# A change to a kernel

A Trainium2 kernel in raw Bass. Each change is traced through the code before it is run; then its result is given, and at the end why.

## The inputs

The reference program's inputs, by name, type and shape:

~~~text
x: float32 [16, 112, 256]
ctx_1024: float32 [16, 375, 256]
mask_Bx1xSxS2_ff1: float32 [16, 1, 112, 375]
g_xattn: float32 [2]
g_ffn: float32 [2]
L0_xattn_Wq: float32 [256, 1024]
L0_xattn_Wk: float32 [256, 1024]
L0_xattn_Wv: float32 [256, 1024]
L0_xattn_Wo: float32 [1024, 256]
L0_xattn_bo: float32 [256]
L0_ffn_w_gate: float32 [768, 256]
L0_ffn_w_up: float32 [768, 256]
L0_ffn_w_down: float32 [256, 768]
L1_xattn_wq_w: float32 [256, 256]
L1_xattn_wq_b: float32 [256]
L1_xattn_wk_w: float32 [256, 256]
L1_xattn_wk_b: float32 [256]
L1_xattn_wv_w: float32 [256, 256]
L1_xattn_wv_b: float32 [256]
L1_xattn_wo_w: float32 [256, 256]
L1_xattn_wo_b: float32 [256]
L1_ffn_norm_weight: float32 [256]
L1_ffn_router_w: float32 [8, 256]
L1_ffn_sw1: float32 [256, 1024]
L1_ffn_sb1: float32 [1024]
L1_ffn_sw2: float32 [1024, 256]
L1_ffn_sb2: float32 [256]
L1_ffn_ew1: float32 [8, 256, 1024]
L1_ffn_eb1: float32 [8, 1024]
L1_ffn_ew2: float32 [8, 1024, 256]
L1_ffn_eb2: float32 [8, 256]
~~~

## The kernel

This version passes the check below. Parts that the changes do not touch are left out, as marked.

~~~python
import concourse.bass as bass
from concourse import mybir
from contextlib import ExitStack
F32 = mybir.dt.float32
F16 = mybir.dt.float16
U32 = mybir.dt.uint32
I32 = mybir.dt.int32
ALU = mybir.AluOpType
ACT = mybir.ActivationFunctionType
AX = mybir.AxisListType
B, S, D, NC = 16, 112, 256, 375
T = B * S
KD = D // 128
NKV, KV = 3, 125
# ... lines 15 to 21 left out
HC1 = FF1 // 128
E = 8
MAXT = (2 * T + E * 127) // 128
ROW = D + 1 + E
W1N, W2N = KD * FF1, HC1 * D
# ... lines 27 to 32 left out
GW = TG * S
NP = H // 2
WS = 32.0
# ... lines 36 to 38 left out
def wait(eng, sem, n):
    if not (isinstance(n, int) and n <= 0):
        eng.wait_ge(sem, n)
# ... lines 42 to 49 left out
    def sb(name, shape, dt=F32):
        return ctx.enter_context(nc.sbuf_tensor(name, shape, dt))
# ... lines 52 to 64 left out
        sb, ps, sem = make_allocators(nc, ctx)
# ... lines 66 to 80 left out
def norm_phase(nc, tag, x_res, ident32, xh, xl, n_out=None, rms_w=None, quant=None, weights=((), 0), start=None,
               quantiser=None):
    with ExitStack() as ctx:
        sb, ps, sem = make_allocators(nc, ctx)
# ... lines 85 to 109 left out
        def _(sp):
# ... lines 111 to 114 left out
            for i, (src, hi, lo) in enumerate(loads):
                wait(sp, w_lo, i - (SB - 1))
# ... lines 117 to 119 left out
        def _(dve):
# ... lines 121 to 174 left out
            if quantiser is not None:
                quantiser.low(dve)
# ... lines 177 to 188 left out
        def _(act):
            def split(i):
# ... lines 191 to 193 left out
                nc.scalar.activation(st, st, ACT.Copy, scale=WS).then_inc(scaled, 1)
                act.wait_ge(scaled, i + 1)
                nc.scalar.activation(hi, st, ACT.Copy).then_inc(w_hi, 1)
# ... lines 197 to 210 left out
            for j in range(NG * KD):
                g, k = j // KD, j % KD
                act.wait_ge(transposed, j + 1)
                nc.scalar.activation(xh[:, k, g * GW:(g + 1) * GW], tp[:, j % 4, 0:GW],
                                     ACT.Copy).then_inc(hi_done, 1)
            if quantiser is not None:
                quantiser.high(act)
# ... lines 218 to 239 left out
def attention0_phase(nc, A, x_res, xh, xl, ident32, tanh_g, ctx16, start):
    SC = float(DH0) ** -0.5 / (WS * WS)
    PW = 384
    with ExitStack() as ctx:
        sb, ps, sem = make_allocators(nc, ctx)
# ... lines 245 to 301 left out
        def _(sp):
            sp.dma_start(ctx32[:], A["ctxT"][:, :, 0:NC].rearrange("k p n -> p k n")).then_inc(ctx_in, 16)
            sp.dma_start(bo[:], A["L0_xattn_bo"].partition_broadcast(S)).then_inc(bo_in, 16)
            for b in range(B):
# ... lines 306 to 309 left out
                wait(sp, ctx_kept, 16 * b)
# ... lines 311 to 313 left out
        def _(pe):
# ... lines 315 to 342 left out
            def job(name, b):
                i = NUMBER[name, b]
                wait(pe, job_lo, i - 1)
# ... lines 346 to 354 left out
            def scores(g):
                b, p = divmod(g, NP)
                pe.wait_ge(job_lo, max(NUMBER[f"K{p}", b], NUMBER[f"Q{p // 4}", b]) + 1)
                wait(pe, exp_done, 2 * g)
                c = b % 2
                for n, (q, k) in enumerate(((qh, kh), (qh, kl), (ql, kh))):
                    for i in range(2):
                        r = slice(64 * i, 64 * i + 64)
                        mm = nc.tensor.matmul(ps_s[:, i, 0:NC], q[r, c, p, :], k[r, c, p, :],
                                              start=(n == 0), stop=(n == 2))
                        if n == 2:
                            mm.then_inc(scored, 1)
            def transposes(g):
                for i in range(2):
                    pe.wait_ge(exp_done, 2 * g + i + 1)
                    wait(pe, pt_lo, 2 * (g - 1) + i + 1)
                    for t in range(NKV):
                        mm = nc.tensor.transpose(ps_t[:, i, t * S:(t + 1) * S],
                                                 p32[:, g % 2, i, t * KV:t * KV + 128], ident32[0:S, 0:S])
                    mm.then_inc(p_transposed, 1)
            def weighted_values(g):
                b, p = divmod(g, NP)
                for i in range(2):
                    h = 2 * p + i
                    pe.wait_ge(pt_lo, 2 * g + i + 1)
                    if h == 0:
                        pe.wait_ge(job_lo, NUMBER["V02", b] + 1)
                        wait(pe, o_ready, 2 * b - 1)
                    if h == 8:
                        pe.wait_ge(job_lo, NUMBER["V12", b] + 1)
                        wait(pe, o_ready, 2 * b)
# ... lines 386 to 406 left out
        def _(act):
            def high(name, b):
                i = NUMBER[name, b]
                bank, c = i % 2, b % 2
                act.wait_ge(job_done, i + 1)
                if name[0] == "V":
                    h, t = int(name[1]), int(name[2])
                    last = nc.scalar.activation(vh[:, t, h * 512:(h + 1) * 512], ps_j[0:KV, bank, :], ACT.Copy)
                elif name[0] == "K":
                    last = nc.scalar.activation(kh[:, c, int(name[1]), :], ps_j[:, bank, 0:NC], ACT.Copy)
                elif name[0] == "Q":
                    p = 4 * int(name[1])
                    last = nc.scalar.activation(qh[:, c, p:p + 4, 0:S], ps_j[:, bank, 0:4 * S].rearrange(
                        "p (h s) -> p h s", h=4), ACT.Copy)
                else:
                    k = 4 * int(name[2])
                    last = nc.scalar.activation(flat(oth[:, k:k + 4, :]), ps_j[:, bank, 0:4 * S], ACT.Copy)
                last.then_inc(job_hi, 1)
            def exponentials(g):
                for i in range(2):
                    act.wait_ge(max_ready, 2 * g + i + 1)
                    h = 2 * (g % NP) + i
                    nc.scalar.activation(p32[:, g % 2, i, 0:NC], ps_s[0:S, i, 0:NC], ACT.Exp,
                                         bias=nb[:, g % 2, i:i + 1], scale=SC,
                                         accum_out=rsum[:, h:h + 1]).then_inc(exp_done, 1)
            def transposed_high(g):
                for i in range(2):
                    act.wait_ge(p_transposed, 2 * g + i + 1)
                    wait(act, pv_done, 2 * (g - 2) + i + 1)
                    nc.scalar.activation(pt[:, g % 2, i, 0, :, 0:S], ps_t[0:KV, i, 0:NKV * S].rearrange(
                        "p (t s) -> p t s", t=NKV), ACT.Copy).then_inc(pt_hi, 1)
            act.wait_ge(ctx_in, 16)
            nc.scalar.activation(cx[:, 0, 0, :, :], ctx32[:], ACT.Copy).then_inc(ctx_hi, 1)
            act.wait_ge(zeroed, 4)
            for name, b in FIRST:
                high(name, b)
            for g in range(SLOTS):
# ... lines 444 to 446 left out
                for name, b in js[:1]:
                    high(name, b)
                if g < G:
                    exponentials(g)
                for name, b in js[1:]:
                    high(name, b)
# ... lines 453 to 470 left out
        def _(dve):
            link = Chain(dve, chain)
            def low(name, b):
                i = NUMBER[name, b]
                bank, c = i % 2, b % 2
                if name == "W":
                    dve.wait_ge(job_done, i + 1)
                    nc.vector.scalar_tensor_tensor(out=x_res[:, b, :], in0=ps_j[0:S, bank, 0:D], scalar=gate[:],
                                                   in1=x_res[:, b, :], op0=ALU.mult, op1=ALU.add).then_inc(job_lo, 1)
                    return
                dve.wait_ge(job_hi, HI_NUMBER[name, b] + 1)
                if name[0] == "V":
                    h, t = int(name[1]), int(name[2])
                    hc = slice(h * 512, (h + 1) * 512)
                    last = nc.vector.tensor_tensor(vl[:, t, hc], ps_j[0:KV, bank, :], vh[:, t, hc], ALU.subtract)
                elif name[0] == "K":
                    p = int(name[1])
                    last = nc.vector.tensor_tensor(kl[:, c, p, :], ps_j[:, bank, 0:NC], kh[:, c, p, :], ALU.subtract)
                elif name[0] == "Q":
                    p = 4 * int(name[1])
                    last = nc.vector.tensor_tensor(
                        ql[:, c, p:p + 4, 0:S], ps_j[:, bank, 0:4 * S].rearrange("p (h s) -> p h s", h=4),
                        qh[:, c, p:p + 4, 0:S], ALU.subtract)
                else:
                    k = 4 * int(name[2])
                    last = nc.vector.tensor_tensor(flat(otl[:, k:k + 4, :]), ps_j[:, bank, 0:4 * S],
                                                   flat(oth[:, k:k + 4, :]), ALU.subtract)
                last.then_inc(job_lo, 1)
            def maxima(g):
                for i in range(2):
                    dve.wait_ge(scored, 2 * g + i + 1)
                    wait(dve, max_ready, 2 * (g - 1) + i + 1)
# ... lines 503 to 509 left out
            def normalise(g):
                b, half = g // NP, (g % NP) // 4
                hh = slice(8 * half, 8 * half + 8)
                dve.wait_ge(exp_done, 2 * g + 2)
                link(nc.vector.reciprocal(rinv[:, hh], rsum[:, hh]))
                dve.wait_ge(pv_done, 2 * g + 2)
                nc.vector.tensor_tensor(
                    on[:, 512 * half:512 * half + 512].rearrange("p (h d) -> p h d", h=8),
                    ps_o[0:S, half, :].rearrange("p (h d) -> p h d", h=8),
                    rinv[:, hh].unsqueeze(2).to_broadcast([S, 8, DH0]), ALU.mult).then_inc(o_ready, 1)
# ... lines 520 to 523 left out
            link(nc.vector.tensor_scalar(gate[:], tanh_g[0:S, 0:1], 1.0 / (WS * WS), None, ALU.mult))
            dve.wait_ge(zeroed, 4)
            for name, b in FIRST:
                low(name, b)
            dve.wait_ge(bo_added, B)
            for g in range(SLOTS):
# ... lines 530 to 532 left out
                for name, b in js[:1]:
                    low(name, b)
# ... lines 535 to 538 left out
                for name, b in js[1:]:
                    low(name, b)
def feed_forward0_phase(nc, A, x_res, xh, xl, ident32, tanh_g):
    with ExitStack() as ctx:
        sb, ps, sem = make_allocators(nc, ctx)
# ... lines 544 to 558 left out
        names = ("job_done", "copied", "reduced", "mx_part", "mx_all", "chain", "scal", "g_rounded", "g_int",
                 "sig_done", "u_rounded", "t_done", "g2_rounded", "w_done", "o_rounded", "o_split", "down_done",
                 "x_done", "sig_raw", "g2_int", "o_hi")
        (job_done, copied, reduced, mx_part, mx_all, chain, scal, g_rounded, g_int, sig_done, u_rounded, t_done,
         g2_rounded, w_done, o_rounded, o_split, down_done, x_done,
         sig_raw, g2_int, o_hi) = (sem(f"f0_{n}") for n in names)
        NJ = 2 * OC0
        KU = 1.0 / WS
        block = ctx.enter_context(nc.Block())
        @block.tensor
        def _(pe):
            def group(g):
                for j in range(NJ):
                    w, o = (wup, wgt)[j // OC0], j % OC0
                    wait(pe, copied, g * NJ + (j - 5))
                    mm = products(nc, pj[:, j % 6, 0:GW], [
                        (w[:, 0, k, o * 128:(o + 1) * 128], w[:, 1, k, o * 128:(o + 1) * 128],
                         xh[:, k, bass.ds(g * GW, GW)], xl[:, k, bass.ds(g * GW, GW)]) for k in range(KD)])
                    mm.then_inc(job_done, 1)
# ... lines 578 to 580 left out
            for t in range(B):
# ... lines 582 to 586 left out
                mm = products(nc, po[0:S, t % 2, 0:D], [
                    (oh[:, g, o, i * S:(i + 1) * S], ol[:, g, o, i * S:(i + 1) * S],
                     wdn[:, 0, o, :], wdn[:, 1, o, :]) for o in range(OC0)])
                mm.then_inc(down_done, 1)
        def gate_sigmoid(act, o):
# ... lines 592 to 594 left out
            nc.scalar.activation(sg_t[:, o % 2, :], G[:, o, :], ACT.Sigmoid, scale=sc[:, 3:4]).then_inc(sig_raw, 1)
            act.wait_ge(sig_raw, o + 1)
            nc.scalar.activation(sg_t[:, o % 2, :], sg_t[:, o % 2, :], ACT.Identity, bias=m_c[:], scale=UQ
                                 ).then_inc(sig_done, 1)
        @block.scalar
        def _(act):
            with act.Fori(0, NG) as g:
                for j in range(NJ):
                    dst, o = (U, G)[j // OC0], j % OC0
                    act.wait_ge(job_done, g * NJ + (j + 1))
                    nc.scalar.activation(dst[:, o, bass.ds(g * GW, GW)], pj[:, j % 6, 0:GW], ACT.Copy
                                         ).then_inc(copied, 1)
            act.wait_ge(scal, 1)
            for o in range(OC0):
                nc.scalar.activation(G[:, o, :], G[:, o, :], ACT.Identity, bias=m_c[:], scale=sc[:, 2:3]
# ... lines 610 to 614 left out
            for o in range(OC0 + 1):
                if o < OC0:
                    nc.scalar.activation(G[:, o, :], G[:, o, :], ACT.Identity, bias=m_c[:], scale=sc[:, 5:6]
                                         ).then_inc(g2_rounded, 1)
                if o >= 1:
                    act.wait_ge(g2_rounded, o)
                    nc.scalar.activation(G[:, o - 1, :], G[:, o - 1, :], ACT.Identity, bias=m_neg[:]
                                         ).then_inc(g2_int, 1)
            act.wait_ge(scal, 3)
            for g in range(NG):
                cc = slice(g * GW, (g + 1) * GW)
                nc.scalar.activation(G[:, :, cc], G[:, :, cc], ACT.Identity, bias=m_c[:], scale=sc[:, 7:8]
                                     ).then_inc(o_rounded, 1)
                act.wait_ge(o_rounded, g + 1)
                nc.scalar.activation(oh[:, g, :, :], G[:, :, cc], ACT.Identity, bias=m_neg[:]).then_inc(o_hi, 1)
# ... lines 630 to 649 left out
        def add_down(dve, g):
            for t in range(g * TG, (g + 1) * TG):
                dve.wait_ge(down_done, t + 1)
# ... lines 653 to 655 left out
        def _(dve):
# ... lines 657 to 669 left out
            def scale_of(raw_max, unit, scale, inv):
                link(nc.vector.tensor_tensor(sc[:, 15:16], raw_max, unit, ALU.mult))
                link(nc.vector.tensor_scalar(scale, sc[:, 15:16], 1.0 / QMAX, 1e-12, ALU.mult, ALU.max))
                link(nc.vector.reciprocal(sc[:, 14:15], scale))
# ... lines 674 to 711 left out
class WeightQuantiser:
# ... lines 713 to 739 left out
    def spread(self, a, m):
        one = self.per_block(a, m)
        return one.unsqueeze(2).to_broadcast([128, one.shape[1], QBLK])
# ... lines 743 to 748 left out
        link = Chain(dve, self.chain)
# ... lines 750 to 762 left out
    def add_magic(self, act, m):
        act.wait_ge(self.divided, m + 1)
        c = self.cols[m]
        self.nc.scalar.activation(self.q[:, c], self.q[:, c], ACT.Identity, bias=self.magic[:]
# ... lines 767 to 778 left out
    def transpose(self, pe):
        for n, (m, k, c0, srcs) in enumerate(self.groups):
            pe.wait_ge(self.ready, m + 1)
            wait(pe, self.lo_done, n - 3)
            for i, s in enumerate(srcs):
                mm = self.nc.tensor.transpose(self.tp[:, n % 4, i * 128:(i + 1) * 128], self.q[:, s:s + 128],
                                              self.ident32[:])
            mm.then_inc(self.transposed, 1)
    def high(self, act):
        for n, (m, k, c0, srcs) in enumerate(self.groups):
            w = 128 * len(srcs)
            act.wait_ge(self.transposed, n + 1)
            self.nc.scalar.activation(self.out[m][:, 0, k, c0:c0 + w], self.tp[:, n % 4, 0:w], ACT.Copy, scale=WS
                                      ).then_inc(self.hi_done, 1)
    def low(self, dve):
        for n, (m, k, c0, srcs) in enumerate(self.groups):
            w = 128 * len(srcs)
            dve.wait_ge(self.hi_done, n + 1)
            self.nc.vector.scalar_tensor_tensor(out=self.out[m][:, 1, k, c0:c0 + w], in0=self.tp[:, n % 4, 0:w],
                                                scalar=WS, in1=self.out[m][:, 0, k, c0:c0 + w], op0=ALU.mult,
                                                op1=ALU.subtract).then_inc(self.lo_done, 1)
def attention1_phase(nc, A, x_res, xh, xl, ident32, ident16, tanh_g, ctx16):
    SC = float(DH1) ** -0.5 / (WS * WS)
    FILL = -1.0e9 / SC
    HG = 8
    HD = HG * DH1
    VW = DH1 + 1
    PW = 384
    with ExitStack() as ctx:
        sb, ps, sem = make_allocators(nc, ctx)
# ... lines 809 to 814 left out
        bias = sb("a1_bias", [128, 3, KD])
# ... lines 816 to 866 left out
        def _(sp):
            def load(b):
# ... lines 869 to 872 left out
                wait(sp, masked, NP * (b - 1))
# ... lines 874 to 880 left out
        def _(pe):
            def job(name, b):
                i, c = NUMBER[name, b], b % 2
                wait(pe, job_lo, i)
# ... lines 885 to 914 left out
            def scores(g):
# ... lines 916 to 918 left out
                wait(pe, masked, g)
                for n, (q, k) in enumerate(((qh, kh), (qh, kl), (ql, kh))):
                    for i in range(2):
                        r = 2 * (p % 4 // 2) + i
                        rows = slice(32 * r, 32 * r + 32)
                        mm = nc.tensor.matmul(ps_s[:, i, 0:NC], q[rows, c, p % 2, half, :], k[rows, c, half, :],
                                              start=(n == 0), stop=(n == 2))
                        if n == 2:
                            mm.then_inc(scored, 1)
            def transposes(g):
                wait(pe, pt_lo, g - 1)
                for i in range(2):
                    pe.wait_ge(exp_done, 2 * g + i + 1)
                    for t in range(NKV):
                        mm = nc.tensor.matmul(ps_t[:, 2 * (g % 2) + i, t * S:(t + 1) * S],
                                              p32[:, g % 2, i, t * KV:t * KV + 128], ident32[0:S, 0:S],
                                              start=(t == 0), stop=(t == NKV - 1), is_transpose=True)
                mm.then_inc(p_transposed, 1)
            def take_high(g):
                pe.wait_ge(pt_hi, g + 1)
                for i in range(2):
                    mm = nc.tensor.matmul(ps_t[:, 2 * (g % 2) + i, 0:NKV * S], neg16[0:KV, :],
                                          pt[:, g % 2, 0, i, :, 0:S], start=False, stop=True, skip_group_check=True)
                mm.then_inc(hi_taken, 1)
            def weighted_values(g):
# ... lines 944 to 946 left out
                if p == 0:
                    pe.wait_ge(job_lo, NUMBER["V0", b] + 1)
                    wait(pe, o_ready, b)
                if p == 4:
                    pe.wait_ge(job_lo, NUMBER["V1", b] + 1)
                for i, h in enumerate(heads(p)):
                    mm = products(nc, ps_o[:, h * VW:(h + 1) * VW], [
                        (pt[:, g % 2, 0, i, t, :], pt[:, g % 2, 1, i, t, :], vh[:, c, t, h, :], vl[:, c, t, h, :])
                        for t in range(NKV)])
                mm.then_inc(pv_done, 1)
# ... lines 957 to 971 left out
        def _(act):
            def high(name, b):
                i, c = NUMBER[name, b], b % 2
                act.wait_ge(job_done, i + 1)
                if name[0] == "V":
                    h = int(name[1])
                    nc.scalar.activation(
                        vh[:, c, :, h * HG:(h + 1) * HG, 0:DH1],
                        ps_j[0:KV, 0:NKV * HD].rearrange("p (t h d) -> p t h d", t=NKV, h=HG), ACT.Copy
                    ).then_inc(job_hi, 1)
                elif name[0] == "K":
                    h = int(name[1])
                    nc.scalar.activation(kh[:, c, h, :], ps_j[:, 0:NC], ACT.Identity, bias=bias[:, 1, h:h + 1]
                                         ).then_inc(job_hi, 1)
                elif name == "Q":
                    for par in range(2):
                        for k in range(KD):
                            nc.scalar.activation(q32[:, par, k, :], ps_j[:, k * S:(k + 1) * S], ACT.Identity,
                                                 bias=bias_q[:, par, k:k + 1], scale=own[:, par:par + 1]
                                                 ).then_inc(q_masked, 1)
                    act.wait_ge(q_masked, 2 * KD * (b + 1))
                    nc.scalar.activation(qh[:, c, :, :, 0:S], q32[:], ACT.Copy).then_inc(job_hi, 1)
                else:
                    for k in range(KD):
                        last = nc.scalar.activation(oth[:, k, :], ps_j[:, k * S:(k + 1) * S], ACT.Identity,
                                                    bias=bias[:, 2, k:k + 1])
                    last.then_inc(job_hi, 1)
            def exponentials(g):
                for i in range(2):
                    act.wait_ge(max_ready, 2 * g + i + 1)
                    nc.scalar.activation(p32[:, g % 2, i, 0:NC], s2[:, g % 2, i, :], ACT.Exp,
                                         bias=nb[:, g % 2, i:i + 1], scale=-1.0).then_inc(exp_done, 1)
            def transposed(g):
                return ps_t[0:KV, 2 * (g % 2):2 * (g % 2) + 2, 0:NKV * S].rearrange("p i (t s) -> p i t s", t=NKV)
            def probabilities_high(g):
                act.wait_ge(p_transposed, g + 1)
                wait(act, pv_done, g - 1)
                nc.scalar.activation(pt[:, g % 2, 0, :, :, 0:S], transposed(g), ACT.Copy).then_inc(pt_hi, 1)
            def probabilities_low(g):
                act.wait_ge(hi_taken, g + 1)
                nc.scalar.activation(pt[:, g % 2, 1, :, :, 0:S], transposed(g), ACT.Copy).then_inc(pt_lo, 1)
            act.wait_ge(small_in, 32)
            nc.scalar.mul(bias[:], bias_in[:], WS).then_inc(bias_ready, 1)
            act.wait_ge(bias_ready, 3)
            act.wait_ge(zeroed, CONSTS)
            for name, b in FIRST:
                high(name, b)
            for g in range(SLOTS):
                if 0 <= g - 1 < G:
                    probabilities_high(g - 1)
                for name, b in slot_job(g):
                    if name != "W":
                        high(name, b)
# ... lines 1025 to 1044 left out
        def _(dve):
# ... lines 1046 to 1049 left out
            def low(name, b):
                i, c = NUMBER[name, b], b % 2
                if name == "W":
                    dve.wait_ge(job_done, i + 1)
                    dve.wait_ge(bo_added, b + 1)
                    nc.vector.scalar_tensor_tensor(out=x_res[:, b, :], in0=ps_j[0:S, 0:D], scalar=gate[:],
                                                   in1=x_res[:, b, :], op0=ALU.mult, op1=ALU.add).then_inc(job_lo, 1)
                    return
                dve.wait_ge(job_hi, HI_NUMBER[name, b] + 1)
                if name[0] == "V":
                    hh = slice(int(name[1]) * HG, int(name[1]) * HG + HG)
                    for t in range(NKV):
                        last = nc.vector.tensor_tensor(
                            vl[:, c, t, hh, 0:DH1],
                            ps_j[0:KV, t * HD:(t + 1) * HD].rearrange("p (h d) -> p h d", h=HG),
                            vh[:, c, t, hh, 0:DH1], ALU.subtract)
                elif name[0] == "K":
                    h = int(name[1])
                    last = less(kl[:, c, h, :], ps_j[:, 0:NC], bias[:, 1, h:h + 1], kh[:, c, h, :])
                elif name == "Q":
                    last = nc.vector.tensor_tensor(ql[:, c, :, :, 0:S].rearrange("p a k s -> p (a k) s"),
                                                   q32[:].rearrange("p a k s -> p (a k) s"),
                                                   qh[:, c, :, :, 0:S].rearrange("p a k s -> p (a k) s"),
                                                   ALU.subtract)
                else:
                    for k in range(KD):
                        last = less(otl[:, k, :], ps_j[:, k * S:(k + 1) * S], bias[:, 2, k:k + 1], oth[:, k, :])
                last.then_inc(job_lo, 1)
            def maxima(g):
# ... lines 1079 to 1082 left out
                wait(dve, max_ready, 2 * (g - 1))
                r = g % 2
                nc.vector.tensor_tensor(s1[:, r], ps_s[0:S, :, 0:NC],
                                        maskt[:, b % 2:b % 2 + 1, :].to_broadcast([S, 2, NC]), ALU.mult
# ... lines 1087 to 1089 left out
                wait(dve, exp_done, 2 * (g - 1))
                nc.vector.memset(pad[:], 0.0)
                for i in range(2):
                    nc.vector.tensor_tensor_reduce(
                        out=s2[:, r, i, :], in0=s1[:, r, i, :], in1=fill[:, r, i, :], scale=-SC,
                        scalar=3.0e38, op0=ALU.add, op1=ALU.min, accum_out=nb[:, r, i:i + 1]
                    ).then_inc(max_ready, 1)
            def normalise(b):
# ... lines 1098 to 1100 left out
                nc.vector.tensor_tensor(on[:].rearrange("p (h d) -> p h d", h=H), o[:, :, 0:DH1],
                                        rinv[:].unsqueeze(2).to_broadcast([S, H, DH1]), ALU.mult).then_inc(o_ready, 1)
            dve.wait_ge(bias_ready, 1)
            dve.wait_ge(own_made, 6)
            for par in range(2):
                nc.vector.tensor_scalar(bias_q[:, par, :], bias[:, 0, :], own[:, par:par + 1], None, ALU.mult
                                        ).then_inc(bias_ready, 1)
            nc.vector.tensor_scalar(bo_g[:], bo[:], tanh_g[0:S, 1:2], None, ALU.mult).then_inc(bo_scaled, 1)
            link(nc.vector.tensor_scalar(gate[:], tanh_g[0:S, 1:2], 1.0 / (WS * WS), None, ALU.mult))
            dve.wait_ge(zeroed, CONSTS)
            for name, b in FIRST:
                low(name, b)
            for g in range(SLOTS):
                if g < G:
                    maxima(g)
                for name, b in slot_job(g):
                    low(name, b)
# ... lines 1118 to 1129 left out
def router_phase(nc, A, xh, xl, rw, norm, slot_idx, tile_expert, tile_hot, wT, b2, xg, acc, stage, arrived,
                 ident32, tanh_g):
    with ExitStack() as ctx:
        sb, ps, sem = make_allocators(nc, ctx)
# ... lines 1134 to 1139 left out
        num_e, num_t = sb("r_num_e", [128, E]), sb("r_num_t", [128, MAXT])
        den, rden = sb("r_den", [S, B]), sb("r_rden", [S, B])
        hot = sb("r_hot", [S, 2, B, E])
        both = sb("r_both", [S, B, E], F16)
        share = sb("r_share", [S, 2, B])
        wts, tmp = sb("r_wts", [S, B, E]), sb("r_tmp", [S, B, E])
        before = sb("r_before", [S, 128], F16)
# ... lines 1147 to 1154 left out
        reach = sb("r_reach", [128, MAXT, E - 1])
        tile_ex = sb("r_tile_ex", [128, MAXT])
# ... lines 1157 to 1165 left out
        def _(sp):
# ... lines 1167 to 1170 left out
            sp.dma_start(xg.rearrange("(p r) d -> p r d", p=128),
                         zeros[:].unsqueeze(1).to_broadcast([128, MAXT, ROW])).then_inc(cleared, 16)
# ... lines 1173 to 1175 left out
        def _(pool):
# ... lines 1177 to 1183 left out
            nc.gpsimd.iota(num_t[:], pattern=[[1, MAXT]], base=0, channel_multiplier=0,
# ... lines 1185 to 1192 left out
        def _(pe):
            for t in range(B):
                tt = slice(t * S, (t + 1) * S)
                mm = products(nc, pr[0:S, t * E:(t + 1) * E], [
                    (xh[:, k, tt], xl[:, k, tt], rw[:, 0, k, :], rw[:, 1, k, :]) for k in range(KD)])
            mm.then_inc(logits, 1)
            pe.wait_ge(consts, 1)
            pe.wait_ge(both_ready, 1)
            for i, m in enumerate((before, ones)):
                mm = nc.tensor.matmul(pc[:, i, 0:B * E], m[:], both[:].rearrange("p t e -> p (t e)"),
                                      start=True, stop=True)
            mm.then_inc(ranked, 1)
            pe.wait_ge(wts_ready, 1)
            for t in range(B):
                mm = nc.tensor.transpose(pT[0:E, t // 4, (t % 4) * S:(t % 4 + 1) * S], wts[:, t, :],
                                         ident32[0:S, 0:S])
            mm.then_inc(transposed, 1)
        @block.scalar
        def _(act):
            act.wait_ge(logits, 1)
            nc.scalar.activation(ex[:], pr[0:S, 0:B * E].rearrange("p (t e) -> p t e", t=B), ACT.Exp,
                                 scale=-1.0 / WS).then_inc(exp_done, 1)
            act.wait_ge(b2_in, 16)
            nc.scalar.activation(b2[:, 0], b2_32[:], ACT.Copy, scale=WS).then_inc(b2_hi, 1)
            act.wait_ge(consts, 1)
            act.wait_ge(transposed, 1)
            nc.scalar.activation(wT[0:E, 0].rearrange("p (g t) s -> p g (t s)", g=4), pT[0:E, :, 0:4 * S],
                                 ACT.Copy).then_inc(wT_hi, 1)
        @block.vector
        def _(dve):
# ... lines 1223 to 1234 left out
            for i in range(2):
                link(nc.vector.tensor_tensor(hot[:, i], num_e[0:S].unsqueeze(1).to_broadcast([S, B, E]),
                                             idxf[:, :, i:i + 1].to_broadcast([S, B, E]), ALU.is_equal))
# ... lines 1238 to 1241 left out
            for i in range(2):
                link(nc.vector.tensor_tensor(share[:, i], top[:, :, i], rden[:], ALU.mult))
                link(nc.vector.tensor_tensor((wts, tmp)[i][:], hot[:, i],
                                             share[:, i].unsqueeze(2).to_broadcast([S, B, E]), ALU.mult))
            link(nc.vector.tensor_tensor(wts[:], wts[:], tmp[:], ALU.add))
            nc.vector.tensor_scalar(norm[:, :, D + 1:ROW], wts[:], tanh_g[0:S, 3:4], 1.0 / WS, ALU.mult, ALU.mult
# ... lines 1248 to 1270 left out
            link(nc.vector.tensor_tensor(slot[:], slot[:], base[0:S].unsqueeze(1).to_broadcast([S, B, E]), ALU.add))
# ... lines 1272 to 1275 left out
            link(nc.vector.tensor_tensor(reach[:], num_t[:].unsqueeze(2).to_broadcast([128, MAXT, E - 1]),
                                         run[:, 0:E - 1].unsqueeze(1).to_broadcast([128, MAXT, E - 1]), ALU.is_ge))
            link(nc.vector.tensor_reduce(tile_ex[:], reach[:], AX.X, ALU.add))
            nc.vector.tensor_copy(tile_expert[:], tile_ex[0:1, :])
            nc.vector.tensor_tensor(tile_hot[:], num_e[:].unsqueeze(1).to_broadcast([128, MAXT, E]),
                                    tile_ex[:].unsqueeze(2).to_broadcast([128, MAXT, E]), ALU.is_equal)
            dve.wait_ge(b2_hi, 1)
            nc.vector.scalar_tensor_tensor(out=b2[:, 1], in0=b2_32[:], scalar=WS, in1=b2[:, 0], op0=ALU.mult,
# ... lines 1284 to 1287 left out
def shared_expert_phase(nc, A, x_res, xh, xl, norm, wh, wl, wT, b2, slot_idx, tile_hot, tile_b1, xg, stage, arrived,
                        tanh_g):
    LAG, RING = 3, 4
    PER = NCH // 4
    with ExitStack() as ctx:
        sb, ps, sem = make_allocators(nc, ctx)
        b1 = sb("s_b1", [128, E + 1, HC1])
        bsel = sb("s_bsel", [128, MAXT, E])
        gate = sb("s_gate", [S, 1])
        h32 = sb("s_h32", [128, 2, GW])
        hh, hl = sb("s_hh", [128, RING, GW], F16), sb("s_hl", [128, RING, GW], F16)
        p1 = ps("s_p1", [128, 4, 512])
        p2 = ps("s_p2", [128, TG, 512])
        names = ("b1_in", "w_hi", "w_lo", "up_done", "relu_done", "h_hi", "h_lo", "down_done", "bias_chain",
                 "added", "gate_made", "scattered")
        (b1_in, w_hi, w_lo, up_done, relu_done, h_hi, h_lo, down_done, bias_chain, added, gate_made,
# ... lines 1304 to 1308 left out
        def _(sp):
            sp.dma_start(b1[:], A["b1T"]).then_inc(b1_in, 16)
            for q in range(LB, NCH):
                wait(sp, w_lo, q - (LB - 1))
# ... lines 1313 to 1325 left out
        def _(act):
            def split(e, slot, q):
                act.wait_ge(arrived[q % LB], (e + 1) * (16 * NCH // LB) + 16 * (q // LB + 1))
                nc.scalar.activation(place(wh, slot, q), stage[:, q % LB, :], ACT.Copy, scale=WS).then_inc(w_hi, 1)
# ... lines 1330 to 1332 left out
            def group(g, weights):
                for j in range(HC1):
                    n = g * HC1 + j
                    act.wait_ge(up_done, n + 1)
                    wait(act, h_lo, n - 1)
                    nc.scalar.activation(h32[:, j % 2, :], p1[:, j % 4, 0:GW], ACT.Relu, bias=b1[:, E, j:j + 1],
                                         scale=1.0 / WS).then_inc(relu_done, 1)
                    act.wait_ge(relu_done, n + 1)
                    wait(act, down_done, n - (RING - 1))
                    nc.scalar.activation(hh[:, j % RING, :], h32[:, j % 2, :], ACT.Copy).then_inc(h_hi, 1)
                    if j // 4 < weights:
                        for q in range(j % 4 * PER, (j % 4 + 1) * PER):
                            split(g * 2 + j // 4, g * 2 + j // 4, q)
            group(0, 2)
            with act.Fori(1, NG - 1) as g:
                group(g, 2)
            group(NG - 1, 1)
            act.wait_ge(down_done, NG * HC1)
            for q in range(NCH):
                split(E - 1, E - 1, q)
        @block.vector
        def _(dve):
            def split(e, slot, q):
                dve.wait_ge(w_hi, e * NCH + (NCH + q + 1))
                nc.vector.scalar_tensor_tensor(out=place(wl, slot, q), in0=stage[:, q % LB, :], scalar=WS,
                                               in1=place(wh, slot, q), op0=ALU.mult, op1=ALU.subtract
                                               ).then_inc(w_lo, 1)
            nc.vector.tensor_scalar(gate[:], tanh_g[0:S, 3:4], 1.0 / WS, None, ALU.mult).then_inc(gate_made, 1)
            for q in range(NCH):
                split(-1, E - 1, q)
# ... lines 1363 to 1371 stand in the diff
                for i in range(TG):
                    xt = x_res[:, bass.ds(g * TG + i, 1), :].rearrange("p a d -> p (a d)")
                    nc.vector.scalar_tensor_tensor(out=xt, in0=p2[0:S, i, 0:D], scalar=gate[:], in1=xt,
                                                   op0=ALU.mult, op1=ALU.add).then_inc(added, 1)
            def group(g, weights, first=False):
                for j in range(HC1):
                    dve.wait_ge(h_hi, g * HC1 + (j + 1))
                    nc.vector.tensor_tensor(hl[:, j % RING, :], h32[:, j % 2, :], hh[:, j % RING, :], ALU.subtract
                                            ).then_inc(h_lo, 1)
                    if j == LAG - 1 and not first:
                        add(g - 1)
                    if j // 4 < weights:
                        for q in range(j % 4 * PER, (j % 4 + 1) * PER):
                            split(g * 2 + j // 4, g * 2 + j // 4, q)
                    if first:
                        choose_bias(j)
            dve.wait_ge(b1_in, 16)
            group(0, 2, first=True)
# ... lines 1390 to 1396 left out
        def _(pe):
            w1h, w1l = (w[:, E - 1, 0:W1N].rearrange("p (k n) -> p k n", k=KD) for w in (wh, wl))
            w2h, w2l = (w[:, E - 1, W1N:].rearrange("p (k n) -> p k n", k=HC1) for w in (wh, wl))
            pe.wait_ge(w_lo, W1N // CH)
            def second(g, j):
                if j == 0:
                    wait(pe, added, g * TG)
# ... lines 1404 to 1407 left out
                pe.wait_ge(h_lo, g * HC1 + (j + 1))
                for i in range(TG):
                    ii, r = slice(i * S, (i + 1) * S), j % RING
                    for part, (a, b) in enumerate(((hh, w2h), (hh, w2l), (hl, w2h))):
                        mm = nc.tensor.matmul(p2[0:S, i, 0:D], a[:, r, ii], b[:, j, :], start=False,
                                              stop=(j == HC1 - 1 and part == 2))
                mm.then_inc(down_done, 1)
            def group(g, first=False):
                for j in range(HC1):
                    wait(pe, relu_done, g * HC1 + (j - 3))
                    jj = slice(j * 128, (j + 1) * 128)
                    products(nc, p1[:, j % 4, 0:GW], [
                        (w1h[:, k, jj], w1l[:, k, jj], xh[:, k, bass.ds(g * GW, GW)], xl[:, k, bass.ds(g * GW, GW)])
                        for k in range(KD)]).then_inc(up_done, 1)
                    if j == LAG and first:
                        pe.wait_ge(w_lo, NCH)
                    if j >= LAG:
                        second(g, j - LAG)
                    elif not first:
                        second(g - 1, j + HC1 - LAG)
            group(0, first=True)
            with pe.Fori(1, NG) as g:
                group(g)
            for j in range(HC1 - LAG, HC1):
                second(NG - 1, j)
def routed_experts_phase(nc, x_res, wh, wl, tile_expert, tile_hot, tile_b1, xg, acc, out, ident32):
    XR, HR, YR = 3, 3, 3
    LAG = 2
    with ExitStack() as ctx:
# ... lines 1437 to 1443 stand in the diff
        spare, picked = sb("e_spare", [128, 2, 1]), sb("e_picked", [128, 2, E])
        share, target = sb("e_share", [128, MAXT, 1]), sb("e_target", [128, MAXT, 1], U32)
# ... lines 1446 to 1454 stand in the diff
        @block.sync
        def _(sp):
            for i in range(MAXT):
                wait(sp, x_transposed, i - XR + 1)
                wait(sp, row_read, i - XR + 1)
                sp.dma_start(xt32[:, i % XR, :], xg[i * 128:(i + 1) * 128, :]).then_inc(xt_in[i % XR], 16)
                if i == XR - 1:
                    sp.dma_start(acc[0:T, :].rearrange("(t p) d -> p t d", p=S), x_res[:]).then_inc(based, 16)
            sp.wait_ge(y_out, 16 * MAXT)
            sp.dma_start(out.rearrange("t p d -> (t p) d"), acc[0:T, :]).then_inc(stored, 16)
            sp.wait_ge(stored, 16)
        @block.tensor
        def _(pe):
            wfh, wfl = (w[:].rearrange("p e n -> p (e n)") for w in (wh, wl))
            first = {}
            def expert(i):
                first[i] = pe.snap(pe.value_load(tile_expert[0:1, i:i + 1], min_val=0, max_val=E - 1) * WN)
            def transpose(i):
                pe.wait_ge(xt_in[i % XR], 16 * (i // XR + 1))
                wait(pe, x_lo, i - 1)
                for k in range(KD):
                    mm = nc.tensor.transpose(px[:, i % 2, k * 128:(k + 1) * 128],
                                             xt32[:, i % XR, k * 128:(k + 1) * 128], ident32[:])
                mm.then_inc(x_transposed, 1)
            def up(i, j):
# ... lines 1480 to 1486 stand in the diff
                     xth[:, i % 2, k * 128:(k + 1) * 128], xtl[:, i % 2, k * 128:(k + 1) * 128])
                    for k in range(KD)])
                if j % 4 == 3:
                    mm.then_inc(up_done, 1)
            def down(i, j):
                if j == 0:
                    wait(pe, y_ready, i - 1)
                if j % 4 == 0:
                    pe.wait_ge(h_lo, 2 * i + j // 4 + 1)
                at = first[i] + (W1N + j * D)
                jj, r = slice(j * 128, (j + 1) * 128), i % HR
                h, l = wfh[:, bass.ds(at, D)], wfl[:, bass.ds(at, D)]
                for n, (a, w) in enumerate(((hh, h), (hl, h), (hh, l))):
                    mm = nc.tensor.matmul(p2[:, i % 2, 0:D], a[:, r, jj], w, start=(j == 0 and n == 0),
                                          stop=(j == HC1 - 1 and n == 2))
                if j == HC1 - 1:
                    mm.then_inc(down_done, 1)
            expert(0)
            transpose(0)
            for i in range(MAXT + LAG):
                if i + 1 < MAXT:
                    expert(i + 1)
                for j in range(HC1):
                    if i < MAXT:
# ... lines 1511 to 1517 stand in the diff
            def split_x(i):
# ... lines 1519 to 1537 stand in the diff
                dve.wait_ge(x_hi, i + 1)
                nc.vector.tensor_tensor(xtl[:, i % 2, :], px[:, i % 2, 0:D], xth[:, i % 2, :], ALU.subtract
                                        ).then_inc(x_lo, 1)
            def read_row(i):
                row, r = xt32[:, i % XR, :], i % 2
                dve.wait_ge(xt_in[i % XR], 16 * (i // XR + 1))
                wait(dve, row_read, i - 1)
                nc.vector.tensor_scalar(spare[:, r, :], row[:, D:D + 1], 0.0, lane[:], ALU.is_equal, ALU.mult)
                nc.vector.tensor_tensor(picked[:, r, :], row[:, D + 1:ROW], tile_hot[:, i, :], ALU.mult
                                        ).then_inc(row_parts, 1)
                dve.wait_ge(row_parts, i + 1)
                nc.vector.scalar_tensor_tensor(out=target[:, i, :], in0=spare[:, r, :], scalar=float(T),
# ... lines 1550 to 1558 stand in the diff
                dve.wait_ge(row_read, i + 1)
                wait(dve, y_out, 16 * (i - YR + 1))
                nc.vector.tensor_scalar(y[:, i % YR, :], p2[:, i % 2, 0:D], share[:, i, :], None, ALU.mult
                                        ).then_inc(y_ready, 1)
# ... lines 1563 to 1588 stand in the diff
                           allow_small_or_imprecise_dtypes=True).then_inc(laned, 1)
            pool.wait_ge(based, 16)
            for i in range(MAXT):
                pool.wait_ge(y_ready, i + 1)
                wait(pool, y_out, 16 * i)
                nc.gpsimd.indirect_dma_start(acc, bass.IndirectOffsetOnAxis(target[:, i, :], 0),
                                             y[:, i % YR, :], None, compute_op=ALU.add).then_inc(y_out, 16)
def moe_phase(nc, A, x_res, xh, xl, ident32, tanh_g, xg, acc, out):
    with ExitStack() as ctx:
        sb, ps, sem = make_allocators(nc, ctx)
        tile_hot = sb("tile_hot", [128, MAXT, E])
        slot_idx = sb("slot_idx", [S, 2, B], U32)
        tile_expert = sb("tile_expert", [1, MAXT], I32)
        tile_b1 = sb("tile_b1", [128, MAXT, HC1])
        wT, b2 = sb("wT", [E + 1, 2, B, S], F16), sb("b2", [E + 1, 2, D], F16)
        wh, wl = sb("wh", [128, E, WN], F16), sb("wl", [128, E, WN], F16)
        with ExitStack() as c2:
            norm = c2.enter_context(nc.sbuf_tensor("norm", [S, B, ROW], F32))
            stage = c2.enter_context(nc.sbuf_tensor("w_stage", [128, LB, CH], F32))
            arrived = [c2.enter_context(nc.semaphore(f"w_in{i}")) for i in range(LB)]
            with ExitStack() as c3:
# ... lines 1610 to 1613 left out
                router_phase(nc, A, xh, xl, rw, norm, slot_idx, tile_expert, tile_hot, wT, b2, xg, acc, stage,
                             arrived, ident32, tanh_g)
            shared_expert_phase(nc, A, x_res, xh, xl, norm, wh, wl, wT, b2, slot_idx, tile_hot, tile_b1, xg, stage,
                                arrived, tanh_g)
        routed_experts_phase(nc, x_res, wh, wl, tile_expert, tile_hot, tile_b1, xg, acc, out, ident32)
def program(nc, A, out):
    with ExitStack() as ctx:
        sb, ps, sem = make_allocators(nc, ctx)
# ... lines 1622 to 1625 left out
        xg = nc.dram_tensor("slots_in", (MAXT * 128, ROW), F32, kind="Internal").ap()
# ... lines 1627 to 1635 left out
def lay_out(inputs, np):
# ... lines 1637 to 1647 left out
    a["b1T"] = np.concatenate([g["L1_ffn_eb1"], g["L1_ffn_sb1"][None]]).reshape(E + 1, HC1, 128).transpose(2, 0, 1)
# ... lines 1649 to 1669 left out
~~~

## The check

Each version is built for the chip and then run in the instruction-level simulator with its race detector on. The run must end, and the outputs must be finite and agree with the reference within bounds. A version can fail by a data race, a semaphore race, a deadlock, NaN or inf, wrong values, a read of memory that it has not written, or a refusal by the build. The simulator fills memory that was never written with NaN and refuses most reads of bytes that still belong to an earlier tile.

## Change 1, to the kernel above

~~~diff
--- before.py
+++ after.py
@@ -1363,9 +1363,8 @@
             dve.wait_ge(gate_made, 1)
             link = Chain(dve, bias_chain)
             def choose_bias(j):
-                link(nc.vector.scalar_tensor_tensor(out=bsel[:], in0=tile_hot[:], scalar=WS,
-                                                    in1=b1[:, 0:E, j].unsqueeze(1).to_broadcast([128, MAXT, E]),
-                                                    op0=ALU.mult, op1=ALU.mult))
+                link(nc.vector.tensor_tensor(bsel[:], tile_hot[:],
+                                             b1[:, 0:E, j].unsqueeze(1).to_broadcast([128, MAXT, E]), ALU.mult))
                 link(nc.vector.tensor_reduce(tile_b1[:, :, j], bsel[:], AX.X, ALU.add))
             def add(g):
                 dve.wait_ge(down_done, g * HC1 + HC1)
@@ -1437,7 +1436,7 @@
         sb, ps, sem = make_allocators(nc, ctx)
         xt32 = sb("e_xt32", [128, XR, ROW])
         xth, xtl = sb("e_xth", [128, 2, D], F16), sb("e_xtl", [128, 2, D], F16)
-        hb, h32 = sb("e_hb", [128, 2, 512]), sb("e_h32", [128, 2, 512])
+        h32 = sb("e_h32", [128, 4, 512])
         hh, hl = sb("e_hh", [128, HR, FF1], F16), sb("e_hl", [128, HR, FF1], F16)
         y = sb("e_y", [128, YR, D])
         lane = sb("e_lane", [128, 1])
@@ -1446,9 +1445,9 @@
         px = ps("e_px", [128, 2, 512])
         p1 = ps("e_p1", [128, 4, 512])
         p2 = ps("e_p2", [128, 2, 512])
-        names = ("x_transposed", "x_hi", "x_lo", "up_done", "biased", "relu_done", "h_hi", "h_lo", "down_done",
+        names = ("x_transposed", "x_hi", "x_lo", "up_done", "relu_done", "h_hi", "h_lo", "down_done",
                  "y_ready", "y_out", "based", "laned", "row_parts", "row_read", "stored")
-        (x_transposed, x_hi, x_lo, up_done, biased, relu_done, h_hi, h_lo, down_done, y_ready, y_out, based, laned,
+        (x_transposed, x_hi, x_lo, up_done, relu_done, h_hi, h_lo, down_done, y_ready, y_out, based, laned,
          row_parts, row_read, stored) = (sem(f"e_{n}") for n in names)
         xt_in = [sem(f"e_xt_in{i}") for i in range(XR)]
         block = ctx.enter_context(nc.Block())
@@ -1480,7 +1479,7 @@
                 if j == 0:
                     pe.wait_ge(x_lo, i + 1)
                 if j % 4 == 0:
-                    wait(pe, biased, 2 * (i - 2) + j // 4 + 1)
+                    wait(pe, relu_done, HC1 * (i - 2) + j + 4)
                 at = [first[i] + (k * FF1 + j * 128) for k in range(KD)]
                 mm = products(nc, p1[:, 2 * (i % 2) + j // 4, (j % 4) * 128:(j % 4 + 1) * 128], [
                     (wfh[:, bass.ds(at[k], 128)], wfl[:, bass.ds(at[k], 128)],
@@ -1511,7 +1510,7 @@
                         up(i, j)
                     if i >= LAG:
                         down(i - LAG, j)
-                    if j == HC1 // 2 and i + 1 < MAXT:
+                    if j == HC1 // 2 - 1 and i + 1 < MAXT:
                         transpose(i + 1)
         @block.scalar
         def _(act):
@@ -1519,19 +1518,30 @@
                 act.wait_ge(x_transposed, i + 1)
                 wait(act, up_done, 2 * (i - 1))
                 nc.scalar.activation(xth[:, i % 2, :], px[:, i % 2, 0:D], ACT.Copy).then_inc(x_hi, 1)
+            def relu(i, j):
+                c = j // 4
+                if j % 4 == 0:
+                    act.wait_ge(up_done, 2 * i + c + 1)
+                    wait(act, h_lo, 2 * (i - 2) + c + 1)
+                nc.scalar.activation(h32[:, 2 * (i % 2) + c, (j % 4) * 128:(j % 4 + 1) * 128],
+                                     p1[:, 2 * (i % 2) + c, (j % 4) * 128:(j % 4 + 1) * 128], ACT.Relu,
+                                     bias=tile_b1[:, i, j:j + 1], scale=1.0 / WS).then_inc(relu_done, 1)
+            def high(i, c):
+                act.wait_ge(relu_done, HC1 * i + 4 * c + 4)
+                wait(act, down_done, i - HR + 1)
+                nc.scalar.activation(hh[:, i % HR, c * 512:(c + 1) * 512], h32[:, 2 * (i % 2) + c, :], ACT.Copy
+                                     ).then_inc(h_hi, 1)
             split_x(0)
             for i in range(MAXT):
-                for c in range(2):
-                    n = i * 2 + c
-                    act.wait_ge(biased, n + 1)
-                    wait(act, h_lo, n - 1)
-                    nc.scalar.activation(h32[:, c, :], hb[:, c, :], ACT.Relu, scale=1.0 / WS).then_inc(relu_done, 1)
-                    act.wait_ge(relu_done, n + 1)
-                    wait(act, down_done, i - HR + 1)
-                    nc.scalar.activation(hh[:, i % HR, c * 512:(c + 1) * 512], h32[:, c, :], ACT.Copy
-                                         ).then_inc(h_hi, 1)
-                    if c == 0 and i + 1 < MAXT:
+                for j in range(HC1):
+                    relu(i, j)
+                    if j == 0 and i >= 1:
+                        high(i - 1, 1)
+                    if j == 3 and i + 1 < MAXT:
                         split_x(i + 1)
+                    if j == 4:
+                        high(i, 0)
+            high(MAXT - 1, 1)
         @block.vector
         def _(dve):
             def split_x(i):
@@ -1550,9 +1560,9 @@
                                                in1=row[:, D:D + 1], op0=ALU.add, op1=ALU.add)
                 nc.vector.tensor_reduce(share[:, i, :], picked[:, r, :], AX.X, ALU.add).then_inc(row_read, 1)
             def low(i, c):
-                n = i * 2 + c
-                dve.wait_ge(h_hi, n + 1)
-                nc.vector.tensor_tensor(hl[:, i % HR, c * 512:(c + 1) * 512], h32[:, c, :],
+                dve.wait_ge(h_hi, 2 * i + c + 1)
+                wait(dve, down_done, i - HR + 1)
+                nc.vector.tensor_tensor(hl[:, i % HR, c * 512:(c + 1) * 512], h32[:, 2 * (i % 2) + c, :],
                                         hh[:, i % HR, c * 512:(c + 1) * 512], ALU.subtract).then_inc(h_lo, 1)
             def result(i):
                 dve.wait_ge(down_done, i + 1)
@@ -1563,26 +1573,17 @@
             dve.wait_ge(laned, 1)
             split_x(0)
             read_row(0)
-            for i in range(MAXT + LAG):
-                if i < MAXT:
-                    for c in range(2):
-                        n = i * 2 + c
-                        dve.wait_ge(up_done, n + 1)
-                        wait(dve, relu_done, n - 1)
-                        nc.vector.tensor_tensor(
-                            hb[:, c, :].rearrange("p (j s) -> p j s", j=4),
-                            p1[:, 2 * (i % 2) + c, :].rearrange("p (j s) -> p j s", j=4),
-                            tile_b1[:, i, 4 * c:4 * c + 4].unsqueeze(2).to_broadcast([128, 4, 128]), ALU.add
-                        ).then_inc(biased, 1)
-                        if c == 0 and i + 1 < MAXT:
-                            split_x(i + 1)
-                if i >= LAG:
-                    result(i - LAG)
+            for i in range(MAXT + LAG + 1):
+                if i > LAG:
+                    result(i - LAG - 1)
+                if 1 <= i <= MAXT:
+                    low(i - 1, 1)
+                if i + 1 < MAXT:
+                    split_x(i + 1)
                 if i < MAXT:
                     low(i, 0)
-                    if i + 1 < MAXT:
-                        read_row(i + 1)
-                    low(i, 1)
+                if i + 1 < MAXT:
+                    read_row(i + 1)
         @block.gpsimd
         def _(pool):
             nc.gpsimd.iota(lane[:], pattern=[[0, 1]], base=0, channel_multiplier=1,
~~~

### Trace

1. The hunks in order.
- `choose_bias`: `tile_b1` loses the factor `WS`; the op becomes `tensor_tensor` into `bsel`.
- `hb` is removed; `h32` grows to `[128, 4, 512]`, the same total bytes as `hb` plus the old `h32`.
- Semaphore `biased` is removed.
- `up` waits on `relu_done` at `HC1 * (i - 2) + j + 4` before writing a `p1` bank.
- `transpose(i + 1)` moves from j = 4 to j = 3.
- ACT: new `relu(i, j)` reads `p1` and `tile_b1`, writes `h32`; new `high(i, c)`; new loop order.
- DVE `low`: new `h32` slot, new `down_done` wait.
- DVE loop: bias add removed, `result` one trip later, `low(i - 1, 1)` deferred.

2. Constants. T = 1792, MAXT = (3584 + 1016) // 128 = 35. FF1 is left out; `hh[:, i % HR, c * 512:(c + 1) * 512]` with c in 0..1 and two `up_done` per tile give HC1 = 8. Per tile: `relu_done` 8, `up_done` 2, `h_hi` 2, `h_lo` 2, `down_done` 1.

3. Values. Old: relu((p1 + WS·b)/WS). New: relu(p1/WS + b), since the Trainium skill's page "ScalarE: Activation LUTs" gives out = func(scale·in + bias). The two agree, because the factor `WS` left `choose_bias`. The bias index: bank c, block j % 4 took `tile_b1[:, i, 4c + j % 4]`, which is `tile_b1[:, i, j:j + 1]`. It is an fp32 `[128,1]` SBUF operand, legal for ACT, like `b1[:, E, j:j + 1]` in the shared phase. `tile_b1` is written by DVE in the earlier phase and now read by ACT; the line that enters that phase's block is left out. `tensor_tensor` has both inputs starting at partition 0, shapes `[128, 35, 8]`.

4. `p1` banks. Does ACT read a bank while PE writes it? `relu` waits `up_done >= 2i + c + 1`, raised on the last matmul of j = 3 or 7, so bank `2(i % 2) + c` is complete. PE rewrites it at tile i + 2. For i = 2, j = 0 the wait is `relu_done >= 4`, relu(0, 0..3); j = 4 needs 8, relu(0, 4..7). For i = 34, j = 4: 264 = all of tile 32. For i = 1: -4 and 0, skipped, first use. The counts match the readers.

5. `h32` slots. `high(i, c)` waits `relu_done >= 8i + 4c + 4`: the four writes of that slot, a same-engine read with its semaphore. Overwrite by relu(i, 4c) waits `h_lo >= 2(i - 2) + c + 1`, which is low(i - 2, c); that instruction waited `h_hi`, so high(i - 2, c) is done as well. ACT order of `high`: (0,0), (0,1), (1,0); DVE order of `low`: the same, so the counts name the right instructions. Last: `high(34, 1)` waits 280 = 8·35, reached; low(34, 1) runs at trip 35.

6. `hh`/`hl` ring of 3. high(3, 0) writes slot 0 after `down_done >= 1`, the end of down(0). low(3, c) has the same wait. down(i, j) waits `h_lo >= 2i + j // 4 + 1`. Writers and readers are ordered both ways.

7. `px`, `xth`, `xtl`. `transpose(i + 1)` waits `x_lo >= i`, DVE split_x(i - 1), the last reader of that bank; its move changes no count. ACT split_x(i + 1) waits `up_done >= 2i`, so up(i - 1) has finished reading that `xth` slot; DVE follows through `x_hi`. Slot reuse holds.

8. `p2`, `share`, `y`. result(k) waits `down_done >= k + 1`; down(k + 2, 0) waits `y_ready >= k + 1`. Trips 3..37 give result(0..34), 35 calls. `row_read >= k + 1` is met since read_row(k) ran at trip k - 1. read_row(i + 1) waits `row_read >= i`, already issued.

9. Is there a cycle from the later `result`? PE trip i: up(i,0), down(i-2,0), ..., up(i,3), down(i-2,3), transpose(i+1), up(i,4), down(i-2,4), ... down(i-2, 0) needs `y_ready >= i - 3`, result(i - 4), the first instruction of DVE trip i - 1. That needs down(i - 4), finished in PE trip i - 2, and `y_out >= 16(i - 6)`, from earlier results. For i = 4: result(0) at DVE trip 3 needs down(0), ended in PE trip 2. All earlier.

10. Remaining PE waits in trip i.
- up(i, 0): `x_lo >= i + 1`, DVE trip i - 1 split_x(i), after low(i - 2, 1). That needs high(i - 2, 1), issued after relu(i - 1, 0), which needs up(i - 1, 3) of the previous PE trip. ACT split_x(i) follows relu(i - 1, 3) and needs transpose(i), also previous trip.
- down(i - 2, 0): low(i - 2, 0), DVE trip i - 2. down(i - 2, 4): low(i - 2, 1), DVE trip i - 1, covered above.
- `xt_in` for tile i + 1: SP waits `row_read >= i - 1`, read_row(i - 2) at DVE trip i - 3.
Each points to an earlier trip.

11. The `down_done` waits. high(i, 0) needs down(i - 3), ended in PE trip i - 1; high(i - 1, 1) needs down(i - 4). In ACT trip i, high(i, 0) follows relu(i, 4), which needs up(i, 7); PE reaches it after down(i - 2, 4..6), needing low(i - 2, 1) from DVE trip i - 1, which depends only on ACT up to relu(i - 1, 0). relu(i, 0) needs low(i - 2, 0), relu(i, 4) low(i - 2, 1), both before DVE needs ACT trip i. DVE trip i: result(i - 3) needs the end of PE trip i - 1, whose needs lie in DVE trip i - 2 or earlier, apart from none in trip i.

12. First trips by hand. PE transpose(0), ACT and DVE split_x(0), up(0, 0..3), transpose(1), up(0, 4..7). ACT relu(0, 0..3), split_x(1) (`up_done` wait 0), relu(0, 4), high(0, 0). DVE trip 0: split_x(1), low(0, 0), read_row(1). PE trip 1 proceeds, `up_done` = 3, relu(1, 0), high(0, 1), low(0, 1). Running.

13. Tail. PE trip 35 runs down(33): `y_ready >= 32` is result(31) at DVE trip 34; `h_lo >= 68` is low(33, 1), trip 34, after relu(34, 0). PE trip 36, down(34): result(32) at DVE trip 35 needs down(32) from PE trip 34; `h_lo >= 70` is low(34, 1), needing `high(34, 1)` and `down_done >= 32`. result(33), result(34) follow; `y_out` reaches 560 and the store is issued.

14. Semaphore ambiguity. `relu_done`, `h_hi`, `h_lo` each have one incrementing engine, attached to engine instructions, and the Trainium skill's page "PSUM — Partial Sum Buffer" states that the ScalarE and VectorE queues are strict FIFO. The removed `wait(dve, relu_done, n - 1)` guarded `hb` only, and `biased` has no user left in the printed lines.

15. Weighing. No fault was found in values, ordering, progress or space. The riskiest new access is ACT reading `p1` while PE writes neighbouring banks; `act.wait_ge(up_done, 2 * i + c + 1)` and `wait(pe, relu_done, HC1 * (i - 2) + j + 4)` close it. The ACT read of `tile_b1` rests on the phase boundary, which is not printed. The version is expected to pass.

Verdict before the run: it passes the check (chance of passing: 85 in 100).

### Result

The version passed the check. It also gave the right result on a Trainium2 chip.

## Why change 1 passed

A near version failed with a data race:

~~~text
PsumBankConflict: PSUM bank conflict (core 0): Activation READ(e_p1) and the earlier PE WRITE(e_p1) both use PSUM bank 2, partitions 0-31, and nothing orders them: the earlier instruction is PE instruction #13142 and engine Activation is only synchronized with PE instructions through #13134.
Prior Instruction I-25583 :  PE Matmult out=[dt.float32@e_p1_set+256:[[2048, 128], [1, 128]]] in=[dt.float16@e_xtl_set:[[512, 128], [1, 128]], dt.float16@wh_set:R[PE_tmp_25580][[32768, 128], [1, 128]]] start_tensor_calc=False stop_tensor_calc=False tile_size=(128, 128) tile_position=(0, 0) 
[cut]
~~~

From that version to this one:

~~~diff
--- before.py
+++ after.py
@@ -1486,5 +1486,6 @@
                      xth[:, i % 2, k * 128:(k + 1) * 128], xtl[:, i % 2, k * 128:(k + 1) * 128])
                     for k in range(KD)])
-                mm.then_inc(up_done, 1)
+                if j % 4 == 3:
+                    mm.then_inc(up_done, 1)
             def down(i, j):
                 if j == 0:
@@ -1516,10 +1517,10 @@
             def split_x(i):
                 act.wait_ge(x_transposed, i + 1)
-                wait(act, up_done, HC1 * (i - 1))
+                wait(act, up_done, 2 * (i - 1))
                 nc.scalar.activation(xth[:, i % 2, :], px[:, i % 2, 0:D], ACT.Copy).then_inc(x_hi, 1)
             def relu(i, j):
                 c = j // 4
-                act.wait_ge(up_done, HC1 * i + j + 1)
                 if j % 4 == 0:
+                    act.wait_ge(up_done, 2 * i + c + 1)
                     wait(act, h_lo, 2 * (i - 2) + c + 1)
                 nc.scalar.activation(h32[:, 2 * (i % 2) + c, (j % 4) * 128:(j % 4 + 1) * 128],
~~~

The weakest place is the new ACT read of `p1`. Each bank holds four 128-column blocks, written by `up(i, j)` for four values of j, and `relu` reads them block by block. The Trainium skill's page "PSUM — Partial Sum Buffer" gives the rule: a TensorE write and a ScalarE read collide on one bank and quadrant even at disjoint columns.

This version raises `up_done` only under `if j % 4 == 3:` and `relu` waits `act.wait_ge(up_done, 2 * i + c + 1)` before the first block, so all four blocks are written before any read. The rewrite two tiles later is held by `wait(pe, relu_done, HC1 * (i - 2) + j + 4)`.

The near version raised `up_done` after every j and waited `HC1 * i + j + 1`, which covers the block being read but not the later blocks of its bank. The message shows an Activation read of `e_p1` unordered against a PE write in bank 2: ACT is synchronized through #13134, the write is #13142. The write is `e_p1_set+256` in a row of 2048 elements, so slot 0 of `p1` (an even tile, c = 0), block j = 2, written while `relu` read an earlier block. Bank 2 is the PSUM bank number, not the slot index; `px`, allocated just before `p1`, takes two banks. That near version on a chip: not run.

The trace in hindsight. The forecast was right. Step 4 decided it: the bank is complete before ACT reads it, and the rewrite waits 4, 8 and 264 recount correctly. One clause of step 11 is false: low(i - 2, 1) depends on ACT up to high(i - 2, 1), which is issued after relu(i - 1, 0), as step 10 says. That instruction still lies in ACT trip i - 1, so no cycle arises. The other steps hold. Step 2 inferred HC1 = 8 because FF1 is left out; the stride 32768 of `wh_set` in the message agrees: 8·(2·1024 + 8·256). Steps 3 and 15 left the ACT read of `tile_b1` resting on the unprinted phase boundary; the pass under the race detector and the right result on the chip settle that doubt for those runs.

To carry over. When a change makes ScalarE read a PSUM bank in column blocks that TensorE fills with several matmul groups, check that the wait covers the last matmul into the whole bank, not only the block being read, and that the bank's next write waits for every block's read.
